# A change to a kernel

A Trainium2 kernel in raw Bass. Each change is traced through the code before it is run; then its result is given, and at the end why.

## The inputs

From the reference program:

~~~python
kernel_name = 'mk_adaln_d1_jaxref_r8_0e0a1a'
~~~

The reference program's inputs, by name, type and shape:

~~~text
L0_attn_hidden_states: float32 [32, 256, 128]
L0_attn_w_q: float32 [32, 128]
L0_attn_w_k: float32 [32, 128]
L0_attn_w_v: float32 [32, 128]
L0_attn_w_o: float32 [128, 32]
L0_attn_gate: float32 [1]
L0_attn_memory: float32 [32, 32]
L0_attn_memory_norm: float32 [32]
L0_ffn_w_gate: float32 [8, 128]
L0_ffn_W1: float32 [8, 128, 512]
L0_ffn_b1: float32 [8, 512]
L0_ffn_W2: float32 [8, 512, 128]
L0_ffn_b2: float32 [8, 128]
L0_c: float32 [32, 128]
L0_wmod: float32 [128, 768]
~~~

## The kernel

This version passes the check below. Parts that the changes do not touch are left out, as marked.

~~~python
import concourse.bass as bass
from concourse import mybir
from contextlib import ExitStack
import numpy as np
def build_adaln_block(nc, A):
    f32, f16 = mybir.dt.float32, mybir.dt.float16
    i32, u32 = mybir.dt.int32, mybir.dt.uint32
    ALU, ACT, AX = mybir.AluOpType, mybir.ActivationFunctionType, mybir.AxisListType
    ds = bass.ds
    BATCH, SEQ, D = 32, 256, 128
    DM = 32
    E, FF = 8, 512
    TOK = 128
    TILES = BATCH * SEQ // TOK
    PAIRS = BATCH // 2
    PT = 4
    W = D + 1
    LN_EPS, CLIP = 1e-5, 1e-6
    GPAIRS = (6, 6, 4)
    GROUPS = len(GPAIRS)
    PAIRS_TO = [sum(GPAIRS[:g + 1]) for g in range(GROUPS)]
    GT = tuple(n * PT for n in GPAIRS)
    G0 = tuple(PT * n - m for n, m in zip(PAIRS_TO, GT))
    GTM = max(GT)
    SLOT, SH = 2 * TOK, 2
    RING = 4
    ST = tuple(2 * TOK * n // SLOT + E - 1 for n in GT)
    S0 = tuple(sum(ST[:g]) for g in range(GROUPS + 1))
    SLOTS = S0[-1]
    LAG = 2 * RING
    BODY = 2 * RING
    TURNS = SLOTS // BODY
    JT = 2 * TOK * GTM // 2 // SLOT
    CH = 4
    CHUNKS = TILES // CH
    YRING = 8
    LN1 = (0, 2 * PT, 6 * PT, TILES)
    NORMS = [0] + [n // PT for n in LN1[1:-1]]
    EARLY = 2
    MIX0 = S0[1] // BODY + 3
    KB = FF // 128
    ctx = ExitStack()
    with ctx:
        def sb(name, shape, dt):
            return ctx.enter_context(nc.sbuf_tensor(name, shape, dt))
        def pb(name, shape, dt):
            return ctx.enter_context(nc.psum_tensor(name, shape, dt))
        def sem(name):
            return ctx.enter_context(nc.semaphore(name))
        X = sb("X", [128, TILES * D], f32)
        GA = sb("GA", [128, BATCH * D], f32)
        ROW = sb("ROW", [128, TILES * 2 * D], f16)
# ... lines 53 to 70 left out
        MEMO = sb("MEMO", [4 * DM, PAIRS, W], f32)
        MR = sb("MR", [4 * DM, 2, W], f32)
# ... lines 73 to 81 left out
        ATT = sb("ATT", [128, 8 * PT * D], f32)
        def attention(n, m=1):
            return ATT[:, n * PT * D:(n + m) * PT * D]
        XN, HT = (attention(n, 2).rearrange("p (b c) -> p b c", b=2) for n in (0, 2))
        T1, XN2, H2T = (attention(n) for n in (4, 6, 7))
        RL = sb("RL", [128, SEQ], f32)
        EX = sb("EX", [128, SEQ], f32)
        SIG = sb("SIG", [128, 2, SEQ], f32)
        KT = sb("KT", [128, 2, SEQ], f32)
        VP = sb("VP", [128, 2, PT, W], f32)
        AM = sb("AM", [128, 2, 3 * TOK], f32)
        DN = sb("DN", [128, 8], f32)
        RC = sb("RC", [128, 8], f32)
# ... lines 95 to 97 left out
        HH = sb("HH", [128, PT * TOK], f16)
        HL = sb("HL", [128, PT * TOK], f16)
        identh = sb("identh", [128, 128], f16)
        wgh = sb("wgh", [128, 2 * E], f16)
        LGT = sb("LGT", [128, TILES * E], f32)
        RT = sb("RT", [128, 12, GTM * E], f32)
        RS = sb("RS", [128, 12, GTM], f32)
        RC16 = sb("RC16", [128, GTM * E], f16)
        CW = sb("CW", [128, 2, TILES], f32)
        POS = sb("POS", [128, 2 * TILES], u32)
        EXPT = sb("EXPT", [128, SLOTS], i32)
        slot_ends = sb("slot_ends", [128, 3, E], f32)
        CMP = sb("CMP", [128, max(ST) * E], f32)
# ... lines 111 to 117 left out
        WST = sb("WST", [128, 2, E * FF], f32)
        W1S, W2S = (WST[:, n, :].bitcast(f16) for n in range(2))
        WT = sb("WT", [128, 2 * FF], f32)
        YG = ROW[:].bitcast(f32)
        b1T = sb("b1T", [128, E * KB], f32)
        b2B = sb("b2B", [128, E * D], f32)
        w_bound = sb("w_bound", [128, 4], f32)
        w_bound_all = sb("w_bound_all", [128, 4], f32)
        f_scales = sb("f_scales", [128, 20], f32)
        zero = sb("zero", [128, 2 * D], f16)
        flag = sb("flag", [1, CHUNKS], f32)
        XT = WT[:].bitcast(f16).rearrange("p (r c) -> p r c", r=4)
        G = attention(0, 4).rearrange("p (r c) -> p r c", r=2)
        GH, GL = (attention(n, 2).bitcast(f16).rearrange("p (r c) -> p r c", r=2) for n in (4, 6))
        YR = VP[:].rearrange("p a b c -> p (a b c)")[:, 0:RING * SH * D].rearrange("p (r c) -> p r c", r=RING)
# ... lines 133 to 137 left out
        psH = pb("psH", [128, 512], f32)
        psU = [[psA[:, 0:512], psA[:, 512:1024]], [psV[:], psH[:]]]
        psD = [psP[:, 0:512], psP[:, 512:1024]]
        xg = [nc.dram_tensor(f"slot_rows{g}", [ST[g] * SLOT, 2 * D], f16).ap() for g in range(GROUPS)]
        yg = [nc.dram_tensor(f"slot_out{g}", [ST[g] * SLOT, D], f32).ap() for g in range(GROUPS)]
        gsc = nc.dram_tensor("gate_rows", [BATCH, 2 * D], f32).ap()
        c_in, small_in, wmod_in, w_in = sem("c_in"), sem("small_in"), sem("wmod_in"), sem("w_in")
        x_in = [sem(f"x_in{n}") for n in range(8)]
        gr_out, ga_in, gb_in = sem("gr_out"), sem("ga_in"), sem("gb_in")
        ones_ready, const_ready, iota_done, route_const = sem("ones_ready"), sem("const_ready"), sem("iota_done"), sem("route_const")
        zero_ready, zeroed = sem("zero_ready"), sem("zeroed")
        setup_link = sem("setup_link")
        c_exp, g_exp, silu_ready = sem("c_exp"), sem("g_exp"), sem("silu_ready")
        mod_mm, prep_mm, ga_mm, memo_ready, fold_ready = (sem("mod_mm"), sem("prep_mm"), sem("ga_mm"), sem("memo_ready"),
                                                            sem("fold_ready"))
        mod_ready, gr_ready, w_ready = sem("mod_ready"), sem("gr_ready"), sem("w_ready")
        ln1_var, ln1_ln, ln1_exp, ln1_ready = sem("ln1_var"), sem("ln1_ln"), sem("ln1_exp"), sem("ln1_ready")
        mr_in = [sem(f"mr_in{j}") for j in range(2)]
        bnd_ready, bnd_all, wb_ready, wb_all = sem("bnd_ready"), sem("bnd_all"), sem("wb_ready"), sem("wb_all")
        ws_scaled, ws_high, ws_ready = sem("ws_scaled"), sem("ws_high"), sem("ws_ready")
        xn_ready, xn_turned, hT_ready = sem("xn_ready"), sem("xn_turned"), sem("hT_ready")
        qk_done, rl_link, er_ready, sig_ready, kt_ready = (sem("qk_done"), sem("rl_link"), sem("er_ready"),
                                                           sem("sig_ready"), sem("kt_ready"))
        v_done, vp_ready, sc_done, av_done = sem("v_done"), sem("vp_ready"), sem("sc_done"), sem("av_done")
        am_ready, am_side, mem_done = sem("am_ready"), sem("am_side"), sem("mem_done")
# ... lines 163 to 167 left out
        parts_turned, row_ready = sem("parts_turned"), sem("row_ready")
# ... lines 169 to 177 left out
        block = ctx.enter_context(nc.Block())
        def ge(eng, s, v):
            if isinstance(v, int) and v <= 0:
                return
            eng.wait_ge(s, v)
        def links(eng, s, base):
            n = [0]
            def link(ins):
                n[0] += 1
                ins.then_inc(s, 1)
                eng.wait_ge(s, base + n[0])
            return link
        def steps(eng, step, route, after={}, first_loop={}):
            for p in range(-1, 4):
                step(p, p % 2, p // 2)
                after.get(p, lambda: None)()
            for g, (first, last) in enumerate(((0, 2), (2, 5))):
                with eng.Fori(first, last) as n:
                    for k in range(2):
                        step(2 * n + 4 + k, k, n + 2, **(first_loop if g == 0 else {}))
                route(g)
            for p in range(PAIRS - 2, PAIRS + 2):
                step(p, p % 2, p // 2)
            route(GROUPS - 1)
        def ffn_loop(eng, stages, mix=None):
            offsets = [d for d, _, needs in stages if needs]
            def numbers(n, lo, hi):
                lo, hi = (c // RING * RING for c in (lo, hi + RING - 1))
                if isinstance(n, int):
                    lo, hi = max(lo, -BODY * n), min(hi, SLOTS - BODY * n)
                if lo >= hi:
                    return {}
                _, values = nc.values_load_multi_w_load_instructions(
                    EXPT[0:1, ds(BODY * n + lo, hi - lo)], engines=[eng.engine], min_val=0, max_val=E - 1,
                    skip_runtime_bounds_check_because="a count of experts, clamped to E - 1 where it is made")
                return dict(zip(range(lo, hi), values))
            def turn(n, steps=BODY, mix=None):
                static = isinstance(n, int)
                e = numbers(n, min(offsets), RING)
                for k in range(steps):
                    if k == RING:
                        e.update(numbers(n, RING, steps))
                    for d, run, needs in stages:
                        t, m = BODY * n + k + d, (k + d) // RING
                        if not static or 0 <= t < SLOTS:
                            run(t, (k + d) % RING, 2 * n + m, e.get(k + d))
                    if mix and k % 2:
                        mix(n - MIX0, n - MIX0, k // 2)
            turn(0)
            if mix:
                with eng.Fori(1, MIX0) as n:
                    turn(n)
                with eng.Fori(MIX0, TURNS) as n:
                    turn(n, mix=mix)
            else:
                with eng.Fori(1, TURNS) as n:
                    turn(n)
            turn(TURNS, SLOTS - TURNS * BODY - min(d for d, _, _ in stages))
        def bisect(bounds, x):
            return sum(b <= x for b in bounds)
        def stored(k, slots):
            return len(range(k, slots, RING))
        def has(p):
            return not isinstance(p, int) or 0 <= p < PAIRS
        def product(kind, b, t, lo=0):
            o = (2 * kind + b) * 512 + t * W
            return psA[:, o + lo:o + W]
        LOCAL, MEMORY = 0, 1
        @block.sync
        def _(sp):
# ... lines 248 to 266 left out
                             ).then_inc(w_in, 16)
            sp.dma_start(b1T[:], A["b1T"]).then_inc(w_in, 16)
            sp.dma_start(b2B[:], A["b2"].rearrange("(o e) d -> o (e d)", o=1).broadcast_to([128, E * D])).then_inc(w_in, 16)
            sp.wait_ge(zero_ready, 1)
            for g in range(GROUPS):
                sp.dma_start(xg[g].rearrange("(t p) d -> p t d", p=128),
                             zero[:].rearrange("p (o d) -> p o d", o=1).broadcast_to([128, ST[g] * SH, 2 * D])).then_inc(zeroed, 16)
            xgu = [t.rearrange("(n p) d -> n p d", p=SLOT) for t in xg]
            ygu = [t.rearrange("(n t p) d -> n p t d", p=128, t=SH) for t in yg]
            def load(g, n, k):
                t = RING * n + k
                if isinstance(n, int):
                    g = bisect(S0, t) - 1
                    if t == S0[g]:
                        sp.wait_ge(scattered[g], 16 * 2 * GT[g])
                ge(sp, up_done, t - RING + 1)
                sp.dma_start_transpose(XT[:, k, :].rearrange("p (c r) -> p c r", c=2), xgu[g][t - S0[g]]).then_inc(xt_in[k], 16)
            def store(g, n, k):
                t = RING * n + k
                if isinstance(n, int):
                    g = bisect(S0, t) - 1
                sp.wait_ge(y_ready, t + 1)
                sp.dma_start(ygu[g][t - S0[g]], YR[:, k, :].rearrange("p (t d) -> p t d", t=SH)).then_inc(y_out[k], 16)
            def ring(n, g=None, h=None):
                for k in range(RING):
                    if not isinstance(n, int) or RING * n + k < SLOTS:
                        load(g, n, k)
                    if not isinstance(n, int) or LAG <= RING * n + k < SLOTS + LAG:
                        store(h, n - LAG // RING, k)
            def memory(n, j):
                p = 2 * n + j
                ge(sp, mem_done, p - 1)
                ge(sp, fold_ready, p - EARLY + 1)
                sp.dma_start(MR[:, j, :], MEMO[:, ds(p, 1), :].rearrange("p o c -> p (o c)")).then_inc(mr_in[j], 16)
            sp.wait_ge(w_ready, 1)
            for j in range(2):
                memory(0, j)
            with sp.Fori(1, PAIRS // 2) as n:
                for j in range(2):
                    memory(n, j)
            sp.wait_ge(ws_ready, 2 * E + 2)
            ring(0)
            sp.wait_ge(v_done, PAIRS)
            sp.dma_start(GA[:].rearrange("p (b d) -> p b d", d=D),
                         gsc[:, D:2 * D].rearrange("(o b) d -> o b d", o=1).broadcast_to([128, BATCH, D])).then_inc(gb_in, 16)
            ring(1)
            n = LAG // RING
# ... lines 314 to 326 left out
            with sp.Fori(0, CHUNKS) as c:
                sp.wait_ge(mixed, c + 1)
                sp.dma_start(outv[c], X[:, ds(c * CH * D, CH * D)].rearrange("p (t d) -> p t d", d=D)).then_inc(out_done, 16)
            sp.wait_ge(out_done, 16 * CHUNKS)
            for k in range(RING):
                sp.wait_ge(y_out[k], 16 * stored(k, SLOTS))
        @block.gpsimd
        def _(pool):
            nc.gpsimd.memset(ones[:], 1.0).then_inc(ones_ready, 1)
            nc.gpsimd.memset(ident[:], 0.0).then_inc(ones_ready, 1)
            nc.gpsimd.memset(mask[:], 1.0).then_inc(ones_ready, 1)
            pool.wait_ge(ones_ready, 3)
            nc.gpsimd.affine_select(out=ident[:], in_=ident[:], compare_op=ALU.not_equal, fill=1.0, base=0,
                                    pattern=[[-1, 128]], channel_multiplier=1).then_inc(const_ready, 1)
# ... lines 341 to 348 left out
            nc.gpsimd.memset(upper[:], 1.0).then_inc(iota_done, 1)
            nc.gpsimd.memset(notfirst[:], 1.0).then_inc(iota_done, 1)
            io = iotaf[:].bitcast(i32)
            lists = ((iota_e, GTM * E, [[0, GTM], [1, E]]), (iota_j, E * JT, [[0, E], [SLOT, JT]]),
                     (iota_s, max(ST) * E, [[1, max(ST)], [0, E]]))
            for n, (t, size, pattern) in enumerate(lists):
                if n:
                    pool.wait_ge(iota_done, 3 + 2 * n)
                nc.gpsimd.iota(io[:, 0:size], pattern=pattern, base=0, channel_multiplier=0).then_inc(iota_done, 1)
                pool.wait_ge(iota_done, 4 + 2 * n)
                nc.gpsimd.tensor_copy(t[:], io[:, 0:size]).then_inc(iota_done, 1)
            nc.gpsimd.affine_select(out=upper[:], in_=upper[:], compare_op=ALU.is_gt, fill=0.0, base=0,
                                    pattern=[[1, 128]], channel_multiplier=-1).then_inc(route_const, 1)
            for g in range(GROUPS):
                nf = notfirst[:, E * G0[g]:E * (G0[g] + GT[g])].rearrange("p (e t) -> p e t", t=GT[g])
                nc.gpsimd.affine_select(out=nf, in_=nf, compare_op=ALU.is_gt, fill=0.0, base=0,
                                        pattern=[[0, E], [1, GT[g]]], channel_multiplier=0).then_inc(route_const, 1)
            pool.wait_ge(bnd_ready, 1)
            nc.gpsimd.partition_all_reduce(bound_all[:, 0:3], bound[:, 0:3], 128, bass.bass_isa.ReduceOp.max).then_inc(bnd_all, 1)
            pool.wait_ge(bnd_all, 1)
            pool.wait_ge(ga_in, 16)
            pool.wait_ge(w_ready, 1)
            for p in range(EARLY, PAIRS):
                ge(pool, fold_ready, p - EARLY)
                for b in range(2):
                    h = slice(b * 64, b * 64 + DM)
                    nc.gpsimd.tensor_tensor(MEMO[h, p, 1:W], GA[h, (2 * p + b) * D:(2 * p + b + 1) * D], memo[h, :],
                                            ALU.mult).then_inc(memo_ready, 1)
                pool.wait_ge(memo_ready, 2 * (p - EARLY + 1))
                pair = GA[:, 2 * p * D:2 * (p + 1) * D].rearrange("p (b d) -> p b d", b=2)
                nc.gpsimd.tensor_tensor(pair, pair, wvo[:].rearrange("p (o d) -> p o d", o=1).broadcast_to([128, 2, D]),
                                        ALU.mult).then_inc(fold_ready, 1)
            pool.wait_ge(wb_ready, 1)
            nc.gpsimd.partition_all_reduce(w_bound_all[:, 0:3], w_bound[:, 0:3], 128, bass.bass_isa.ReduceOp.max).then_inc(wb_all, 1)
            for c in range(2 * E):
                parts = WST[:, c // E, c % E * FF:(c % E + 1) * FF].bitcast(f16)
                wt = WT[:, c % 2 * FF:(c % 2 + 1) * FF]
                pool.wait_ge(ws_scaled, c + 1)
                nc.gpsimd.tensor_copy(parts[:, 0:FF], wt).then_inc(ws_high, 1)
                pool.wait_ge(ws_high, c + 1)
                nc.gpsimd.tensor_tensor(parts[:, FF:2 * FF], wt, parts[:, 0:FF], ALU.subtract).then_inc(ws_ready, 1)
            pool.wait_ge(zeroed, 16 * GROUPS)
            def scatter(g):
                pool.wait_ge(pos_ready, g + 1)
                pool.wait_ge(row_ready, PAIRS_TO[g])
                for t in range(G0[g], G0[g] + GT[g]):
                    for k in range(2):
                        nc.gpsimd.indirect_dma_start(
                            xg[g], bass.IndirectOffsetOnAxis(ap=POS[:, k * TILES + t:k * TILES + t + 1], axis=0),
                            ROW[:, t * 2 * D:(t + 1) * 2 * D], None).then_inc(scattered[g], 16)
            def gather(c, g):
                if c >= YRING:
                    pool.wait_ge(mixed, c - YRING + 1)
                for k in range(2):
                    for t in range(CH):
                        o, i = ((c % YRING) * 2 * CH + k * CH + t) * D, k * TILES + c * CH + t
                        nc.gpsimd.indirect_dma_start(
                            YG[:, o:o + D], None, yg[g],
                            bass.IndirectOffsetOnAxis(ap=POS[:, i:i + 1], axis=0)).then_inc(gathered[c % 2], 16)
            def landed(c):
                pool.wait_ge(gathered[c % 2], 16 * 2 * CH * (c // 2 + 1))
                nc.gpsimd.memset(flag[:, c:c + 1], 0.0).then_inc(rows_in, 1)
            for g in range(GROUPS):
                scatter(g)
            for g in range(GROUPS):
                pool.wait_ge(scattered[g], 16 * 2 * GT[g])
            for g in range(GROUPS):
                for k in range(RING):
                    pool.wait_ge(y_out[k], 16 * stored(k, S0[g + 1]))
                for c in range(G0[g] // CH, (G0[g] + GT[g]) // CH):
                    gather(c, g)
# ... lines 420 to 423 left out
        def _(act):
            nc.scalar.preload_act_table_set("natural_log_exp_and_others")
            act.wait_ge(c_in, 16)
            nc.scalar.activation(c_den[:], cT[:], ACT.Exp, scale=-1.0).then_inc(c_exp, 1)
            act.wait_ge(small_in, 16 * 7)
            nc.scalar.activation(gate_terms[:, 0:1], gate[:], ACT.Exp, scale=-1.0).then_inc(g_exp, 1)
            def scale_weights(n, k):
                c = 8 * n + 2 * k
                for i in range(2):
                    ge(act, ws_ready, c + i + 1)
                    o = ds((c + i) * FF, FF)
                    nc.scalar.activation(WT[:, i * FF:(i + 1) * FF], WST[:].rearrange("p n c -> p (n c)")[:, o], ACT.Copy,
                                         scale=f_scales[:, ds(n, 1)]).then_inc(ws_scaled, 1)
            def first_norm(n):
                a, b = LN1[n:n + 2]
                act.wait_ge(ln1_var, n + 1)
                nc.scalar.activation(ln1_scratch[:, a:b], ln1_scratch[:, 2 * TILES + a:2 * TILES + b], ACT.Ln).then_inc(ln1_ln, 1)
                act.wait_ge(ln1_ln, n + 1)
                nc.scalar.activation(rstd1[:, a:b], ln1_scratch[:, a:b], ACT.Exp, scale=-0.5).then_inc(ln1_exp, 1)
            first_norm(0)
            def step(p, j, half, weights=False):
                q, r = p - 1, p - 2
                if has(r):
                    ge(act, var_ready, r + 1)
                    nc.scalar.activation(rstd2[:, 1, :], rstd2[:, 0, :], ACT.Ln).then_inc(ln2_ln, 1)
                    ge(act, ln2_ln, r + 1)
                    nc.scalar.activation(rstd2[:, 2, :], rstd2[:, 1, :], ACT.Exp, scale=-0.5).then_inc(ln2_exp, 1)
                if has(p):
                    ge(act, qk_done, p + 1)
                    ge(act, sig_ready, p)
                    nc.scalar.activation(RL[:], psQK[:, 0:SEQ], ACT.Relu, scale=-1.0).then_inc(rl_link, 1)
                    ge(act, rl_link, p + 1)
                    nc.scalar.activation(EX[:], RL[:], ACT.Exp, scale=-1.0).then_inc(er_ready, 1)
                if has(q):
                    ge(act, am_ready, q + 1)
                    nc.scalar.activation(AM[:, :, TOK:SEQ], psS.rearrange("p (b c) -> p b c", b=2)[:, :, TOK:SEQ],
                                         ACT.Copy).then_inc(am_side, 1)
                if has(r):
                    ge(act, xn2_turned, r + 1)
# ... lines 463 to 471 left out
                    ge(act, parts_turned, r)
                    nc.scalar.activation(HH[:], H2T[:], ACT.Copy).then_inc(hi_ready, 1)
                if has(p + 1):
                    if isinstance(p, int) and p + 1 in NORMS:
# ... lines 476 to 490 left out
                if has(p):
# ... lines 492 to 495 left out
                    nc.scalar.activation(VP[:, j, :, 1:W], psV[:].rearrange("p (t d) -> p t d", d=D),
                                         ACT.Copy).then_inc(vp_ready, 1)
                if has(p + 1):
                    if isinstance(p, int) and p == -1:
# ... lines 500 to 506 left out
                    last.then_inc(hT_ready, 1)
                if weights:
                    scale_weights(half - 2, 2 * j + 1)
                if has(r):
                    ge(act, parts_turned, r + 1)
                    nc.scalar.activation(ROW[:, ds(r * PT * 2 * D, PT * 2 * D)], psH[:].bitcast(f16),
                                         ACT.Copy).then_inc(row_ready, 1)
            def route(g):
                ge(act, z_ready, g + 1)
                nc.scalar.activation(RT[:, 1, :], RT[:, 0, :], ACT.Exp).then_inc(ez_ready, 1)
            steps(act, step, route, {0: lambda: first_norm(1), 1: lambda: first_norm(2), 3: lambda: act.wait_ge(ln1_ready, 3)},
                  first_loop={"weights": True})
            def gelu(t, k, n, e):
                ge(act, up_done, t + 1)
                ge(act, glow_ready, t - 1)
                for m in range(KB):
                    last = nc.scalar.activation(G[:, k % 2, m * SLOT:(m + 1) * SLOT],
                                                psU[k % 2][m // 2][:, m % 2 * SLOT:(m % 2 + 1) * SLOT],
                                                ACT.Gelu, bias=b1T[:, ds(e * KB + m, 1)], scale=f_scales[:, 2:3])
                last.then_inc(g_ready, 1)
            act.wait_ge(ws_ready, 2 * E + 2)
            act.wait_ge(pos_ready, 1)
            ffn_loop(act, ((0, gelu, True),))
        TOP, TINY = 2.0 ** 14, 2.0 ** -40
        def pow2(link, out, x):
            link(nc.vector.tensor_scalar(out.bitcast(i32), x.bitcast(i32), 0x7F800000, None, ALU.bitwise_and))
        @block.vector
        def _(dve):
# ... lines 535 to 540 left out
            def moments(link, sv, mean, d, v):
                link(nc.vector.tensor_tensor(mean, sv[:, 1, :], sv[:, 4, :], ALU.add))
                link(nc.vector.tensor_tensor(d, sv[:, 1, :], sv[:, 4, :], ALU.subtract))
                link(nc.vector.tensor_tensor(v, sv[:, 2, :], sv[:, 5, :], ALU.add))
                link(nc.vector.tensor_scalar(mean, mean, 0.5, None, ALU.mult))
                link(nc.vector.scalar_tensor_tensor(out=d, in0=d, scalar=0.25, in1=d, op0=ALU.mult, op1=ALU.mult))
                link(nc.vector.tensor_scalar(v, v, 1.0 / D, LN_EPS, ALU.mult, ALU.add))
                return nc.vector.tensor_tensor(v, v, d, ALU.add)
            def newton(link, y, v, a):
                link(nc.vector.scalar_tensor_tensor(out=a, in0=y, scalar=-0.5, in1=v, op0=ALU.mult, op1=ALU.mult))
                link(nc.vector.tensor_tensor(a, a, y, ALU.mult))
                return nc.vector.scalar_tensor_tensor(out=y, in0=a, scalar=1.5, in1=y, op0=ALU.add, op1=ALU.mult)
            def statistics(n):
                a, b = LN1[n:n + 2]
                for t in range(a, b):
                    if t % 8 == 0:
                        dve.wait_ge(x_in[t // 8], 16)
                    last = nc.vector.bn_stats(stats1[:, t * 6:t * 6 + 6], X[:, t * D:t * D + D])
                link(last)
                sv = stats1[:, 6 * a:6 * b].rearrange("p (t k) -> p k t", k=6)
                moments(link, sv, mean1[:, a:b], m[1][:, a:b], m[2][:, a:b]).then_inc(ln1_var, 1)
            def refine(n):
                a, b = LN1[n:n + 2]
                dve.wait_ge(ln1_exp, n + 1)
                link(newton(link, rstd1[:, a:b], m[2][:, a:b], m[3][:, a:b]))
                nc.vector.scalar_tensor_tensor(out=shift1[:, a:b], in0=mean1[:, a:b], scalar=-1.0, in1=rstd1[:, a:b],
                                               op0=ALU.mult, op1=ALU.mult).then_inc(ln1_ready, 1)
# ... lines 568 to 606 left out
            def norm(out, x, mean, rstd):
                return nc.vector.tensor_scalar(out, x, mean, rstd, ALU.subtract, ALU.mult)
# ... lines 609 to 611 left out
                def inverse(kind, n):
                    d, c = (t[:, 4 * kind:4 * kind + 4] for t in (DN, RC))
                    nc.vector.tensor_scalar(d.rearrange("p (k t) -> p k t", k=2), dens[:, 2 * kind:2 * kind + 2], CLIP, None,
                                            ALU.max).then_inc(rc_link, 1)
                    ge(dve, rc_link, n)
                    nc.vector.reciprocal(c, d).then_inc(rc_ready, 1)
                    ge(dve, rc_ready, n)
# ... lines 619 to 676 left out
            def route(g):
                link = route_link
                gt, first, n = GT[g], G0[g], GT[g] * E
                flat = lambda k: RT[:, k, 0:n]
                te = lambda k: flat(k).rearrange("p (t e) -> p t e", e=E)
                et = lambda k: flat(k).rearrange("p (e t) -> p e t", t=gt)
                turned = lambda k: flat(k).rearrange("p (e t) -> p t e", t=gt)
                row = lambda k: RS[:, k, 0:gt]
                wide = lambda k: row(k).rearrange("p (t o) -> p t o", o=1).broadcast_to([128, gt, E])
                tt, ts, stt = nc.vector.tensor_tensor, nc.vector.tensor_scalar, nc.vector.scalar_tensor_tensor
                lg = LGT[:, first * E:(first + gt) * E].rearrange("p (t e) -> p t e", e=E)
                dve.wait_ge(lgt_ready, PAIRS_TO[g])
                dve.wait_ge(route_const, GROUPS + 1)
                link(nc.vector.tensor_reduce(row(0), lg, AX.X, ALU.max))
                tt(te(0), lg, wide(0), ALU.subtract).then_inc(z_ready, 1)
                ge(dve, ez_ready, g + 1)
                nc.vector.tensor_reduce(row(1), te(1), AX.X, ALU.add)
                def best(src, top, mask_, value):
                    link(nc.vector.tensor_reduce(row(top), te(src), AX.X, ALU.max))
                    link(tt(te(4), te(src), wide(top), ALU.is_equal))
                    link(stt(out=flat(5), in0=flat(4), scalar=-float(E), in1=iota_e[:, 0:n], op0=ALU.mult, op1=ALU.add))
                    link(nc.vector.tensor_reduce(row(5), te(5), AX.X, ALU.min))
                    link(tt(te(mask_), te(5), wide(5), ALU.is_equal))
                best(1, 3, 2, 0)
                nc.vector.reciprocal(row(2), row(1))
                link(stt(out=flat(6), in0=flat(2), scalar=-2.0, in1=flat(1), op0=ALU.mult, op1=ALU.add))
                best(6, 4, 3, 1)
                nc.vector.tensor_tensor(RC16[:, 0:n], flat(2), flat(3), ALU.add).then_inc(choice_ready, 1)
                tt(CW[:, 0, first:first + gt], row(3), row(2), ALU.mult)
                tt(CW[:, 1, first:first + gt], row(4), row(2), ALU.mult)
                ge(dve, rank_done, g + 1)
                tot = psH[:, 0:n].rearrange("p (t e) -> p e t", e=E)
                link(nc.vector.tensor_copy(et(7), tot))
                link(nc.vector.tensor_tensor_scan(flat(8), notfirst[:, E * first:E * (first + gt)], flat(7), 0.0, ALU.mult, ALU.add))
                full = RT[:, 9, 0:E * JT].rearrange("p (e j) -> p e j", j=JT)
                link(tt(full, et(8)[:, :, gt - 1:gt].broadcast_to([128, E, JT]),
                        iota_j[:].rearrange("p (e j) -> p e j", j=JT), ALU.is_gt))
                link(nc.vector.tensor_reduce(slot_ends[:, 0, :], full, AX.X, ALU.add))
                link(nc.vector.tensor_tensor_scan(slot_ends[:, 1, :], ones[:, 0:E], slot_ends[:, 0, :], 0.0, ALU.mult, ALU.add))
                link(tt(slot_ends[:, 2, :], slot_ends[:, 1, :], slot_ends[:, 0, :], ALU.subtract))
                link(tt(flat(9), flat(8), flat(7), ALU.subtract))
                link(stt(out=et(10), in0=slot_ends[:, 2, :].rearrange("p (e o) -> p e o", o=1).broadcast_to([128, E, gt]),
                         scalar=float(SLOT), in1=et(9), op0=ALU.mult, op1=ALU.add))
                tt(te(11), psV[:, 0:n].rearrange("p (t e) -> p t e", e=E), turned(10), ALU.add).then_inc(rbase_link, 1)
                ge(dve, rbase_link, g + 1)
                both = lambda k: RT[:, k:k + 2, 0:n].rearrange("p k (t e) -> p k t e", e=E)
                place = te(11).rearrange("p (o t) e -> p o t e", o=1).broadcast_to([128, 2, gt, E])
                link(tt(both(4), both(2), place, ALU.mult))
                link(nc.vector.tensor_reduce(RS[:, 6:8, 0:gt], both(4), AX.X, ALU.add))
                nc.vector.tensor_copy(POS[:].rearrange("p (k t) -> p k t", k=2)[:, :, first:first + gt], RS[:, 6:8, 0:gt])
                cmp = CMP[:, 0:ST[g] * E].rearrange("p (s e) -> p s e", e=E)
                link(tt(cmp, slot_ends[:, 1, :].rearrange("p (o e) -> p o e", o=1).broadcast_to([128, ST[g], E]),
                        iota_s[:, 0:ST[g] * E].rearrange("p (s e) -> p s e", e=E), ALU.is_le))
                link(nc.vector.tensor_reduce(iotaf[:, 0:ST[g]], cmp, AX.X, ALU.add))
                ts(EXPT[:, S0[g]:S0[g + 1]], iotaf[:, 0:ST[g]], E - 1.0, None, ALU.min).then_inc(pos_ready, 1)
# ... lines 732 to 748 left out
            def weight_bounds():
                dve.wait_ge(w_in, 64)
                for n in range(2):
                    nc.vector.tensor_reduce(w_bound[:, n:n + 1], WST[:, n, :], AX.X, ALU.max, apply_absolute_value=True)
                nc.vector.tensor_reduce(w_bound[:, 2:3], b1T[:], AX.X, ALU.max, apply_absolute_value=True).then_inc(wb_ready, 1)
            def weight_scales():
                dve.wait_ge(wb_all, 1)
# ... lines 756 to 763 left out
                link(nc.vector.scalar_tensor_tensor(out=f_scales[:, 2:3], in0=f_scales[:, 9:10], scalar=TOP ** -2, in1=x_scales[:, 5:6],
                                                    op0=ALU.mult, op1=ALU.mult))
                nc.vector.scalar_tensor_tensor(out=f_scales[:, 4:5], in0=f_scales[:, 10:11], scalar=TOP ** -2, in1=f_scales[:, 11:12],
                                               op0=ALU.mult, op1=ALU.mult).then_inc(ws_ready, 2)
            def other_statistics():
                statistics(1)
                refine(1)
            def last_statistics():
                refine(2)
                weight_bounds()
            steps(dve, step, route, {-1: scales, 0: other_statistics, 1: lambda: statistics(2), 2: last_statistics, 3: weight_scales})
            def split(t, k, n, e):
                ge(dve, g_ready, t + 1)
                ge(dve, down_done, t - 1)
                nc.vector.tensor_scalar(GH[:, k % 2, :], G[:, k % 2, :], f_scales[:, 3:4], None, ALU.mult).then_inc(ghigh_ready, 1)
                ge(dve, ghigh_ready, t + 1)
                nc.vector.scalar_tensor_tensor(out=GL[:, k % 2, :], in0=G[:, k % 2, :], scalar=f_scales[:, 3:4],
                                               in1=GH[:, k % 2, :], op0=ALU.mult, op1=ALU.subtract).then_inc(glow_ready, 1)
            def rows(t, k, n, e):
                ge(dve, down_done, t + 1)
                ge(dve, y_out[k], 16 * n)
                halves = lambda ap: ap.rearrange("p (h d) -> p h d", h=SH)
                bias = b2B[:, ds(e * D, D)].rearrange("p (o d) -> p o d", o=1).broadcast_to([128, SH, D])
                nc.vector.scalar_tensor_tensor(out=halves(YR[:, k, :]), in0=halves(psD[k % 2][:, 0:SH * D]),
                                               scalar=f_scales[:, 4:5], in1=bias, op0=ALU.mult, op1=ALU.add).then_inc(y_ready, 1)
            def mix(c, place, part):
                y = YG[:, ds(place * 2 * CH * D, 2 * CH * D)].rearrange("p (k t d) -> p k t d", k=2, t=CH)
# ... lines 791 to 814 left out
        def _(pe):
# ... lines 816 to 834 left out
            def step(p, j, half):
# ... lines 836 to 873 left out
                if has(r):
# ... lines 875 to 885 left out
                    for t in range(PT):
                        for n, part in enumerate((HH, HL)):
                            last = nc.tensor.transpose(ph[:, (2 * t + n) * D:(2 * t + n + 1) * D],
                                                       part[:, t * TOK:(t + 1) * TOK], identh[:])
                    last.then_inc(parts_turned, 1)
                if has(p + 1):
                    ge(pe, xn_ready, p + 2)
                    ge(pe, hT_ready, p + 1)
                    if isinstance(p, int) and p == -1:
                        pe.wait_ge(mod_ready, 1)
                        pe.wait_ge(route_const, GROUPS + 1)
                    for t in range(PT):
                        last = nc.tensor.transpose(psX[:, t * D:(t + 1) * D], XN[:, 1 - j, t * D:(t + 1) * D], ident[:])
                    last.then_inc(xn_turned, 1)
                if has(p):
# ... lines 901 to 905 left out
                        mm(psS[:, o:o + SEQ], kT[:, 0:TOK], qT, start=True, stop=True)
                        last = mm(psS[:, o + SEQ:o + SEQ + TOK], kT[:, TOK:SEQ], qT[:, TOK:SEQ], start=True, stop=True)
                    last.then_inc(sc_done, 1)
                    ge(pe, mr_in[j], 16 * (half + 1))
                    for b in range(2):
                        for t in range(2):
                            last = mm(product(MEMORY, b, t), SIG[b * 64:b * 64 + DM, j, t * TOK:(t + 1) * TOK],
                                      MR[b * 64:b * 64 + DM, j, :], start=True, stop=True)
                    last.then_inc(mem_done, 1)
            def route(g):
                pe.wait_ge(choice_ready, g + 1)
                pe.wait_ge(vp_ready, min(PAIRS, PAIRS_TO[g] + 2))
                pe.wait_ge(row_ready, PAIRS_TO[g])
                n = GT[g] * E
                mm(psV[:, 0:n], upper[:], RC16[:, 0:n], start=True, stop=True)
                mm(psH[:, 0:n], onesh[:], RC16[:, 0:n], start=True, stop=True).then_inc(rank_done, 1)
                pe.wait_ge(rbase_link, g + 1)
            steps(pe, step, route)
            def up(t, k, n, e):
                ge(pe, xt_in[k], 16 * (n + 1))
                ge(pe, g_ready, t - 1)
                for m in range(KB):
                    o = psU[k % 2][m // 2][:, m % 2 * SLOT:(m % 2 + 1) * SLOT]
                    for c, (a, b) in enumerate(((0, 0), (0, 1), (1, 0))):
                        last = mm(o, W1S[:, ds(e * 2 * FF + a * FF + m * 128, 128)], XT[:, k, b * SLOT:(b + 1) * SLOT],
                                  start=(c == 0), stop=(c == 2))
                last.then_inc(up_done, 1)
            def down(t, k, n, e):
                ge(pe, glow_ready, t + 1)
                ge(pe, y_ready, t - 1)
                for h in range(SH):
                    for m in range(KB):
                        i = m * SLOT + h * TOK
                        for c, (a, b) in enumerate(((GH, 0), (GH, 1), (GL, 0))):
                            last = mm(psD[k % 2][:, h * D:(h + 1) * D], a[:, k % 2, i:i + TOK],
                                      W2S[:, ds(e * 2 * FF + b * FF + m * D, D)],
                                      start=(m == 0 and c == 0), stop=(m == KB - 1 and c == 2))
                last.then_inc(down_done, 1)
            pe.wait_ge(ws_ready, 2 * E + 2)
            pe.wait_ge(lgt_ready, PAIRS)
            pe.wait_ge(row_ready, PAIRS)
            pe.wait_ge(pos_ready, 1)
            pe.wait_ge(t2_ready, PAIRS)
            ffn_loop(pe, ((0, up, True), (-2, down, True)))
def kernel(**inputs):
# ... lines 951 to 969 left out
    A = {k: nc.dram_tensor("in_" + k, v.shape, mybir.dt.float32, kind="ExternalInput").ap() for k, v in arrays.items()}
    A["out"] = nc.dram_tensor("out", (8192, 128), mybir.dt.float32, kind="ExternalOutput").ap()
# ... lines 972 to 975 left out
~~~

## The check

Each version is built for the chip and then run in the instruction-level simulator with its race detector on. The run must end, and the outputs must be finite and agree with the reference within bounds. A version can fail by a data race, a semaphore race, a deadlock, NaN or inf, wrong values, a read of memory that it has not written, or a refusal by the build. The simulator fills memory that was never written with NaN and refuses most reads of bytes that still belong to an earlier tile. The race detector takes semaphore waits and drains, with what follows from them, as order. Queue order serves between TensorE's matmuls and transposes, except in the row-tile case below; on another engine it does not order a compute instruction's write after an earlier compute instruction's read, whatever the distance. It also counts as data races, when nothing orders them, two engines on one PSUM bank and 32-partition quadrant, reads included; two matmuls from different row tiles of one tiling mode into one bank and quadrant; and two Pool instructions in which different Q7 cores both read or both write the same 16 partitions, the cores being counted from each operand's start partition. A wait on an engine's compute instruction covers its earlier compute instructions. Most reads of SBUF or PSUM bytes last written under another tensor's name are refused, padding included.

## Change 1, to the kernel above

~~~diff
--- before.py
+++ after.py
@@ -37,6 +37,9 @@
     LN1 = (0, 2 * PT, 6 * PT, TILES)
     NORMS = [0] + [n // PT for n in LN1[1:-1]]
     EARLY = 2
+    LOOPED = 4
+    ZS = 8
+    ZERO0 = tuple(sum(-(-s // ZS) for s in ST[:g]) for g in range(GROUPS + 1))
     MIX0 = S0[1] // BODY + 3
     KB = FF // 128
     ctx = ExitStack()
@@ -118,6 +121,7 @@
         WST = sb("WST", [128, 2, E * FF], f32)
         W1S, W2S = (WST[:, n, :].bitcast(f16) for n in range(2))
         WT = sb("WT", [128, 2 * FF], f32)
+        WS = ROW[:].bitcast(f32)[:, TILES * D - FF:]
         YG = ROW[:].bitcast(f32)
         b1T = sb("b1T", [128, E * KB], f32)
         b2B = sb("b2B", [128, E * D], f32)
@@ -145,7 +149,7 @@
         x_in = [sem(f"x_in{n}") for n in range(8)]
         gr_out, ga_in, gb_in = sem("gr_out"), sem("ga_in"), sem("gb_in")
         ones_ready, const_ready, iota_done, route_const = sem("ones_ready"), sem("const_ready"), sem("iota_done"), sem("route_const")
-        zero_ready, zeroed = sem("zero_ready"), sem("zeroed")
+        zero_ready, zeroed = sem("zero_ready"), [sem(f"zeroed{g}") for g in range(GROUPS)]
         setup_link = sem("setup_link")
         c_exp, g_exp, silu_ready = sem("c_exp"), sem("g_exp"), sem("silu_ready")
         mod_mm, prep_mm, ga_mm, memo_ready, fold_ready = (sem("mod_mm"), sem("prep_mm"), sem("ga_mm"), sem("memo_ready"),
@@ -154,7 +158,7 @@
         ln1_var, ln1_ln, ln1_exp, ln1_ready = sem("ln1_var"), sem("ln1_ln"), sem("ln1_exp"), sem("ln1_ready")
         mr_in = [sem(f"mr_in{j}") for j in range(2)]
         bnd_ready, bnd_all, wb_ready, wb_all = sem("bnd_ready"), sem("bnd_all"), sem("wb_ready"), sem("wb_all")
-        ws_scaled, ws_high, ws_ready = sem("ws_scaled"), sem("ws_high"), sem("ws_ready")
+        ws_scaled, ws_own, ws_high, ws_ready = sem("ws_scaled"), sem("ws_own"), sem("ws_high"), sem("ws_ready")
         xn_ready, xn_turned, hT_ready = sem("xn_ready"), sem("xn_turned"), sem("hT_ready")
         qk_done, rl_link, er_ready, sig_ready, kt_ready = (sem("qk_done"), sem("rl_link"), sem("er_ready"),
                                                            sem("sig_ready"), sem("kt_ready"))
@@ -187,17 +191,18 @@
                 ins.then_inc(s, 1)
                 eng.wait_ge(s, base + n[0])
             return link
-        def steps(eng, step, route, after={}, first_loop={}):
+        def steps(eng, step, route, after={}, first_loop={}, last=lambda: None):
             for p in range(-1, 4):
                 step(p, p % 2, p // 2)
                 after.get(p, lambda: None)()
-            for g, (first, last) in enumerate(((0, 2), (2, 5))):
-                with eng.Fori(first, last) as n:
+            for g, (first, end) in enumerate(((0, 2), (2, 5))):
+                with eng.Fori(first, end) as n:
                     for k in range(2):
                         step(2 * n + 4 + k, k, n + 2, **(first_loop if g == 0 else {}))
                 route(g)
             for p in range(PAIRS - 2, PAIRS + 2):
                 step(p, p % 2, p // 2)
+            last()
             route(GROUPS - 1)
         def ffn_loop(eng, stages, mix=None):
             offsets = [d for d, _, needs in stages if needs]
@@ -267,10 +272,6 @@
                              ).then_inc(w_in, 16)
             sp.dma_start(b1T[:], A["b1T"]).then_inc(w_in, 16)
             sp.dma_start(b2B[:], A["b2"].rearrange("(o e) d -> o (e d)", o=1).broadcast_to([128, E * D])).then_inc(w_in, 16)
-            sp.wait_ge(zero_ready, 1)
-            for g in range(GROUPS):
-                sp.dma_start(xg[g].rearrange("(t p) d -> p t d", p=128),
-                             zero[:].rearrange("p (o d) -> p o d", o=1).broadcast_to([128, ST[g] * SH, 2 * D])).then_inc(zeroed, 16)
             xgu = [t.rearrange("(n p) d -> n p d", p=SLOT) for t in xg]
             ygu = [t.rearrange("(n t p) d -> n p t d", p=128, t=SH) for t in yg]
             def load(g, n, k):
@@ -293,18 +294,21 @@
                         load(g, n, k)
                     if not isinstance(n, int) or LAG <= RING * n + k < SLOTS + LAG:
                         store(h, n - LAG // RING, k)
-            def memory(n, j):
-                p = 2 * n + j
-                ge(sp, mem_done, p - 1)
-                ge(sp, fold_ready, p - EARLY + 1)
-                sp.dma_start(MR[:, j, :], MEMO[:, ds(p, 1), :].rearrange("p o c -> p (o c)")).then_inc(mr_in[j], 16)
-            sp.wait_ge(w_ready, 1)
-            for j in range(2):
-                memory(0, j)
-            with sp.Fori(1, PAIRS // 2) as n:
-                for j in range(2):
-                    memory(n, j)
-            sp.wait_ge(ws_ready, 2 * E + 2)
+            def clear(n):
+                for g, a in enumerate(ZERO0[1:]):
+                    if ZERO0[g] <= n < a:
+                        s = (n - ZERO0[g]) * ZS
+                        rows = xg[g][s * SLOT:min(s + ZS, ST[g]) * SLOT, :].rearrange("(t p) d -> p t d", p=128)
+                        sp.dma_start(rows, zero[:].rearrange("p (o d) -> p o d", o=1).broadcast_to([128, rows.shape[1], 2 * D])
+                                     ).then_inc(zeroed[g], 16)
+            sp.wait_ge(zero_ready, 1)
+            for p in range(LOOPED, PAIRS):
+                sp.wait_ge(fold_ready, p - EARLY + 1)
+                if p > LOOPED + 1:
+                    sp.wait_ge(mem_done, p - 1)
+                sp.dma_start(MR[:, p % 2, :], MEMO[:, p, :]).then_inc(mr_in[p % 2], 16)
+                clear(p - LOOPED)
+            sp.wait_ge(ws_ready, 2 * E + 4)
             ring(0)
             sp.wait_ge(v_done, PAIRS)
             sp.dma_start(GA[:].rearrange("p (b d) -> p b d", d=D),
@@ -380,15 +384,24 @@
                                         ALU.mult).then_inc(fold_ready, 1)
             pool.wait_ge(wb_ready, 1)
             nc.gpsimd.partition_all_reduce(w_bound_all[:, 0:3], w_bound[:, 0:3], 128, bass.bass_isa.ReduceOp.max).then_inc(wb_all, 1)
+            pool.wait_ge(ws_ready, 1)
             for c in range(2 * E):
-                parts = WST[:, c // E, c % E * FF:(c % E + 1) * FF].bitcast(f16)
-                wt = WT[:, c % 2 * FF:(c % 2 + 1) * FF]
-                pool.wait_ge(ws_scaled, c + 1)
+                w = WST[:, c // E, c % E * FF:(c % E + 1) * FF]
+                parts = w.bitcast(f16)
+                if c % 2:
+                    wt = WS
+                    nc.gpsimd.tensor_tensor(wt, w, f_scales[:, c // E:c // E + 1].broadcast_to([128, FF]),
+                                            ALU.mult).then_inc(ws_own, 1)
+                    pool.wait_ge(ws_own, c // 2 + 1)
+                else:
+                    wt = WT[:, c // 2 % 2 * FF:(c // 2 % 2 + 1) * FF]
+                    pool.wait_ge(ws_scaled, c // 2 + 1)
                 nc.gpsimd.tensor_copy(parts[:, 0:FF], wt).then_inc(ws_high, 1)
                 pool.wait_ge(ws_high, c + 1)
                 nc.gpsimd.tensor_tensor(parts[:, FF:2 * FF], wt, parts[:, 0:FF], ALU.subtract).then_inc(ws_ready, 1)
-            pool.wait_ge(zeroed, 16 * GROUPS)
+                pool.wait_ge(ws_ready, c + 5)
             def scatter(g):
+                pool.wait_ge(zeroed[g], 16 * (ZERO0[g + 1] - ZERO0[g]))
                 pool.wait_ge(pos_ready, g + 1)
                 pool.wait_ge(row_ready, PAIRS_TO[g])
                 for t in range(G0[g], G0[g] + GT[g]):
@@ -429,11 +442,12 @@
             nc.scalar.activation(gate_terms[:, 0:1], gate[:], ACT.Exp, scale=-1.0).then_inc(g_exp, 1)
             def scale_weights(n, k):
                 c = 8 * n + 2 * k
-                for i in range(2):
-                    ge(act, ws_ready, c + i + 1)
-                    o = ds((c + i) * FF, FF)
-                    nc.scalar.activation(WT[:, i * FF:(i + 1) * FF], WST[:].rearrange("p n c -> p (n c)")[:, o], ACT.Copy,
-                                         scale=f_scales[:, ds(n, 1)]).then_inc(ws_scaled, 1)
+                ge(act, ws_ready, c + 1)
+                nc.scalar.activation(WT[:, k % 2 * FF:(k % 2 + 1) * FF], WST[:].rearrange("p n c -> p (n c)")[:, ds(c * FF, FF)],
+                                     ACT.Copy, scale=f_scales[:, ds(n, 1)]).then_inc(ws_scaled, 1)
+            def rows(s):
+                ge(act, parts_turned, s + 1)
+                nc.scalar.activation(ROW[:, ds(s * PT * 2 * D, PT * 2 * D)], psH[:].bitcast(f16), ACT.Copy).then_inc(row_ready, 1)
             def first_norm(n):
                 a, b = LN1[n:n + 2]
                 act.wait_ge(ln1_var, n + 1)
@@ -448,6 +462,8 @@
                     nc.scalar.activation(rstd2[:, 1, :], rstd2[:, 0, :], ACT.Ln).then_inc(ln2_ln, 1)
                     ge(act, ln2_ln, r + 1)
                     nc.scalar.activation(rstd2[:, 2, :], rstd2[:, 1, :], ACT.Exp, scale=-0.5).then_inc(ln2_exp, 1)
+                if has(p - 3):
+                    rows(p - 3)
                 if has(p):
                     ge(act, qk_done, p + 1)
                     ge(act, sig_ready, p)
@@ -507,15 +523,11 @@
                     last.then_inc(hT_ready, 1)
                 if weights:
                     scale_weights(half - 2, 2 * j + 1)
-                if has(r):
-                    ge(act, parts_turned, r + 1)
-                    nc.scalar.activation(ROW[:, ds(r * PT * 2 * D, PT * 2 * D)], psH[:].bitcast(f16),
-                                         ACT.Copy).then_inc(row_ready, 1)
             def route(g):
                 ge(act, z_ready, g + 1)
                 nc.scalar.activation(RT[:, 1, :], RT[:, 0, :], ACT.Exp).then_inc(ez_ready, 1)
             steps(act, step, route, {0: lambda: first_norm(1), 1: lambda: first_norm(2), 3: lambda: act.wait_ge(ln1_ready, 3)},
-                  first_loop={"weights": True})
+                  first_loop={"weights": True}, last=lambda: rows(PAIRS - 1))
             def gelu(t, k, n, e):
                 ge(act, up_done, t + 1)
                 ge(act, glow_ready, t - 1)
@@ -524,7 +536,7 @@
                                                 psU[k % 2][m // 2][:, m % 2 * SLOT:(m % 2 + 1) * SLOT],
                                                 ACT.Gelu, bias=b1T[:, ds(e * KB + m, 1)], scale=f_scales[:, 2:3])
                 last.then_inc(g_ready, 1)
-            act.wait_ge(ws_ready, 2 * E + 2)
+            act.wait_ge(ws_ready, 2 * E + 4)
             act.wait_ge(pos_ready, 1)
             ffn_loop(act, ((0, gelu, True),))
         TOP, TINY = 2.0 ** 14, 2.0 ** -40
@@ -764,7 +776,7 @@
                 link(nc.vector.scalar_tensor_tensor(out=f_scales[:, 2:3], in0=f_scales[:, 9:10], scalar=TOP ** -2, in1=x_scales[:, 5:6],
                                                     op0=ALU.mult, op1=ALU.mult))
                 nc.vector.scalar_tensor_tensor(out=f_scales[:, 4:5], in0=f_scales[:, 10:11], scalar=TOP ** -2, in1=f_scales[:, 11:12],
-                                               op0=ALU.mult, op1=ALU.mult).then_inc(ws_ready, 2)
+                                               op0=ALU.mult, op1=ALU.mult).then_inc(ws_ready, 4)
             def other_statistics():
                 statistics(1)
                 refine(1)
@@ -906,11 +918,15 @@
                         mm(psS[:, o:o + SEQ], kT[:, 0:TOK], qT, start=True, stop=True)
                         last = mm(psS[:, o + SEQ:o + SEQ + TOK], kT[:, TOK:SEQ], qT[:, TOK:SEQ], start=True, stop=True)
                     last.then_inc(sc_done, 1)
-                    ge(pe, mr_in[j], 16 * (half + 1))
+                    held = MEMO[:, p, :] if isinstance(p, int) and p < LOOPED else MR[:, j, :]
+                    if not isinstance(p, int) or p >= LOOPED:
+                        pe.wait_ge(mr_in[j], 16 * (half - LOOPED // 2 + 1))
+                    elif p >= EARLY:
+                        pe.wait_ge(memo_ready, 2 * (p - EARLY + 1))
                     for b in range(2):
                         for t in range(2):
                             last = mm(product(MEMORY, b, t), SIG[b * 64:b * 64 + DM, j, t * TOK:(t + 1) * TOK],
-                                      MR[b * 64:b * 64 + DM, j, :], start=True, stop=True)
+                                      held[b * 64:b * 64 + DM, :], start=True, stop=True)
                     last.then_inc(mem_done, 1)
             def route(g):
                 pe.wait_ge(choice_ready, g + 1)
@@ -941,7 +957,7 @@
                                       W2S[:, ds(e * 2 * FF + b * FF + m * D, D)],
                                       start=(m == 0 and c == 0), stop=(m == KB - 1 and c == 2))
                 last.then_inc(down_done, 1)
-            pe.wait_ge(ws_ready, 2 * E + 2)
+            pe.wait_ge(ws_ready, 2 * E + 4)
             pe.wait_ge(lgt_ready, PAIRS)
             pe.wait_ge(row_ready, PAIRS)
             pe.wait_ge(pos_ready, 1)
~~~

### Trace

1. The diff in order.
   - Constants: `LOOPED = 4`, `ZS = 8`, `ZERO0`.
   - `WS`: the last FF f32 columns of `ROW`.
   - `zeroed` becomes one semaphore per group; `ws_own` is new.
   - `steps` gains `last`, called before the final `route`; a local is renamed `end`.
   - SP: the zeroing moves from the start into a static loop over p = 4..15 with the `MR` loads; the `w_ready` wait goes; `ws_ready` target is 2E+4.
   - Pool: odd weight chunks are scaled on Pool into `WS`, even ones taken from `WT`; `scatter` waits `zeroed[g]`.
   - ACT: `scale_weights` does one even chunk; the `ROW` copy becomes `rows(p - 3)` early in the step, with `rows(15)` in `last`.
   - DVE: `ws_ready` starts at 4.
   - PE: pairs 0..3 read `MEMO` directly, later ones `MR`; final `ws_ready` is 2E+4.

2. Zeroing counts. ST = (31, 31, 23), so the chunks are 4, 4, 3 and `ZERO0` = (0, 4, 8, 11). SP calls `clear(0)` to `clear(11)`; 11 matches no group. For n = 3, s = 24 and the end is min(32, 31) = 31, seven slots, 14 blocks of 128 rows. Group 2 ends with s = 16..23. `zeroed` reaches 64, 64, 48, equal to `16 * (ZERO0[g + 1] - ZERO0[g])`. Only full totals are waited for; the Trainium skill's DMA page warns that the early completions of two DMAs in flight on one semaphore can fill a smaller count. `scatter(g)` waits before writing `xg[g]`. Closed.

3. `MR` loads. p = 4 waits `fold_ready` ≥ 3, p = 15 waits 14; Pool gives 14 (pairs 2..15). Each fold follows Pool's own wait on `memo_ready`, so `MEMO[:, p]` is written. Refill: p = 6 waits `mem_done` ≥ 5, pairs 0..4, so the reader of slot 0 (pair 4) is done; p = 15 waits 14, pairs 0..13. PE waits `16 * (half - 2 + 1)`: pair 4 gives 16, pair 8 gives 48, pair 15 (half 7) gives 96, the sixth load of slot 1. The numbers match.

4. Direct `MEMO` reads. Pair 2 waits `memo_ready` 2, pair 3 waits 4, and Pool gives two per pair in order. Operand partitions are 0..31 and 64..95 on both sides, f32 against f32, 129 columns. Pairs 0 and 1 have no new wait; they rest on the writer before `w_ready`, in left-out lines (partly left out: step, scales). The preceding `SIG` wait in PE may cover it through the same engine; not decided here.

5. Weight semaphores. DVE adds 4, Pool 16, total 20 = 2E+4. ACT's c = 8n + 2k waits c + 1. For c = 4 that is 5, Pool's chunk 0 done, the earlier user of WT half 0. For c = 14 it is 15, Pool through chunk 10, the earlier user of half 1. Pool takes half `c // 2 % 2` and waits `ws_scaled` c//2 + 1: c = 14 gives half 1 and 8. Pool's `ws_ready` c + 5 is 4 plus its own c + 1. One call of `scale_weights` is in a left-out line; the printed call covers odd k.

6. Odd chunks alone. Pool reads raw `w`, multiplies by the stride-0 f32 `f_scales` column into `WS`, and waits `ws_own`; only then does `tensor_copy` overwrite the first half of the chunk. The subtraction waits `ws_high`. Then `ws_ready` c + 5 is awaited before the next use of `WS`. `f_scales` is covered by `pool.wait_ge(ws_ready, 1)`. SBUF operands only, legal on GPSIMD. Inside Pool this closes.

7. Who else holds the bytes of `WS`? `ROW` has 64·256 = 16384 f16 = 8192 f32 columns per partition. `WS` is f32 columns 7680..8191, f16 columns 15360..16383. `rows(s)` writes from `s * 1024`, 1024 wide; s = 15 is 15360..16383. The overlap with pair 15 is exact.

8. Does anything order Pool's last `WS` use before `rows(15)`? Pool's uses are c = 1, 3, ..., 15. ACT's `rows(15)` runs from `last` and waits only `parts_turned` 16, a PE increment. ACT's greatest earlier `ws_ready` wait is 15 (c = 14), Pool through chunk 10. Chunks 11, 13 and 15 write and read `WS` after that. `act.wait_ge(ws_ready, 2 * E + 4)` stands after `steps`, so after `rows(15)`; the PE and SP waits on that total do not precede PE's `parts_turned` 16 either, since PE's stands after `steps` and SP's after its last `MR` load.

9. Could another Pool signal pass through PE or DVE? After the folds Pool raises only `wb_all`, `ws_own`, `ws_high`, `ws_ready`, `scattered`, `gathered` and `rows_in`. `wb_all` precedes the weight loop. `MR` for pair 15 depends on `fold_ready` 14, also before it. `scattered` reaches SP's `load`, later than the attention loads. A left-out wait on the final weight total would have needed the new constant and would show in the diff. Nothing printed orders chunks 11, 13, 15 against the ACT write. Time between them is not order to the detector. Finding: a write-write and read-write conflict on `ROW`.

10. Moved `rows`. PE `route(0)` still waits `row_ready` 6. The first loop ends at p = 7, where ACT now copies only pair 4; pair 5 is copied in step 8. ACT passes `route(0)` because DVE raises `z_ready` before its `rank_done` wait. In step 8 ACT first waits `var_ready` 7 for r = 6, then `rows(5)`. If DVE raises that in its own step 8, DVE is still in `route(0)` waiting `rank_done`, which PE holds for `row_ready` 6: a cycle. If DVE raises it at the end of step 7, the chain runs. The DVE step is left out, so this stays open. For group 2, `last` puts `rows(15)` before `route`, and that closes.

11. Other `psH` use: `route` on PE still waits for the copies it needs, and `scatter` waits `row_ready` `PAIRS_TO[g]`. The `identh` transposes' guard on `psH` is left out. Space does not grow beyond names, since `WS` is an alias.

12. Weighing. The unordered sharing of `ROW` pair 15 between Pool's odd chunks 11 to 15 and ACT's `rows(15)` follows from printed lines on every schedule that reaches it. The cycle around `route(0)` would be met earlier but needs an unseen placement of `var_ready`. The forecast is a data race on the tail of `ROW`, with a deadlock as the second possibility.

Verdict before the run: it fails with a data race (chance of passing: 12 in 100).

### Result

The version failed with a data race.

~~~text
RaceCondition: Single-core race (core 0)
WRITE(ROW) without proper synchronization with prior op READ(ROW) which is Pool instruction #115, but this WRITE is only synchronized with Pool instructions through #102.
Prior Instruction I-744 :  PL TensorTensor wait:S[ws_high]>=16 out=[dt.float16@WST_set+15872:[[16384, 128], [1, 512]]] in=[dt.float32@ROW_set+7680:[[8192, 128], [1, 512]], dt.float16@WST_set+15360:[[16384, 128], [1, 512]]] op=AluOpType.subtract  update:S[ws_ready]++1
Current Instruction I-2509 : ACT Activation wait:S[parts_turned]>=16 out=[dt.float16@ROW_set+15360:[[16384, 128], [1, 1024]]] in=[dt.float16@psH_set:[[1024, 128], [1, 1024]], 0, 1, 0] func=ActivationFunctionType.Copy  update:S[row_ready]++1
~~~

## Trying a fix

Steps 7 to 9 found this. I-744, Pool #115, is chunk 15's subtraction, reading f32 columns from 7680; I-2509 is `rows(15)`, writing f16 columns from 15360. ACT is synchronized only through #102. It needs the final `ws_ready` total before that copy; earlier copies miss `WS`.

~~~diff
--- before.py
+++ after.py
@@ -528,5 +528,6 @@
                 nc.scalar.activation(RT[:, 1, :], RT[:, 0, :], ACT.Exp).then_inc(ez_ready, 1)
             steps(act, step, route, {0: lambda: first_norm(1), 1: lambda: first_norm(2), 3: lambda: act.wait_ge(ln1_ready, 3)},
-                  first_loop={"weights": True}, last=lambda: rows(PAIRS - 1))
+                  first_loop={"weights": True},
+                  last=lambda: (act.wait_ge(ws_ready, 2 * E + 4), rows(PAIRS - 1)))
             def gelu(t, k, n, e):
                 ge(act, up_done, t + 1)
~~~

The total 20 is DVE's 4 plus Pool's 16, so the wait covers every use of `WS`. Pool's chunks need only `ws_scaled` 8, which ACT supplies in its first loop, so the wait should not close a cycle. The remaining risks are the open points: pairs 0 and 1 of `MEMO`, the unseen `psH` guards and the order around `route(0)`. They weigh less than the closed fault. Chance of passing: 85 in 100.

The patched version passed the check.

The pass confirms that the new wait orders `rows(15)` after Pool's last use of `WS`, without a cycle; the patched version was not run on a chip. The patch cures the fault and keeps the change. It gives up the overlap of the last row copy with Pool's remaining chunks. The forecast's "which ACT supplies in its first loop" is partly a guess: the even-k calls of `scale_weights` stand on a left-out line. Its "need only" leaves out DVE's part: the chunks also stand behind `wb_ready` and DVE's increment of `ws_ready`, which DVE's hooks after steps 2 and 3 raise. Moving `WS` off `ROW` would also remove the conflict, if SBUF has 2 KiB per partition to spare, which the printed lines do not show.

## Why change 1 failed

A buffer's bytes may go to another engine only when waits, direct or through other engines, order its first access after the last conflicting use under the old name. This follows from the code and the message; the Trainium skill's architecture page calls unsynchronised access by independent engines a real hazard. In the earlier kernel both scratch halves lay in `WT`, so the same `ROW` copy met no Pool scratch. A late Pool on a chip could put row data into W2's parts or scratch into pair 15's rows (not run); whether timing brings it about is unknown.

The trace in hindsight. The forecast was right. Steps 7 and 8 decided it, and both hold. In step 2, `s = 16..23` holds only with 23 as the excluded end, since group 2 has 23 slots and its last chunk clears slots 16 to 22. The chunk counts 4, 4, 3, the `mr_in` target 96 and the total 20 recount correctly. Step 4 (who writes `MEMO` for pairs 0 and 1), step 10 (where `var_ready` is raised) and step 11 (the guard on `psH`) rested on left-out lines. The possible cycle of step 10 is not in the patched version: it keeps the moved `rows(p - 3)` and ended. That pass also settles steps 4 and 11 for the checker only.

To carry over. When scratch is aliased onto a buffer's tail that another engine fills later, find the latest access of the scratch user that the engine's waits before the fill cover, directly or through other engines, and compare it with the user's last access.
